# A change to a kernel

A Trainium2 kernel in raw Bass. Each change is traced through the code before it is run; then its result is given, and at the end why.

## The inputs

From the reference program:

~~~python
kernel_name = 'mk_cond_seq_d4_seqx_r4_36b2bd'
~~~

The reference program's inputs, by name, type and shape:

~~~text
x: float32 [64, 64, 256]
cond_256: float32 [64, 64]
L0_cond_norm_w: float32 [256, 64]
L0_cond_up_w: float32 [2048, 256]
L0_cond_down_w: float32 [256, 1024]
L1_cond_attn_gamma_w: float32 [256, 64]
L1_cond_attn_beta_w: float32 [256, 64]
L1_cond_W_q: float32 [256, 256]
L1_cond_W_k: float32 [256, 256]
L1_cond_W_v: float32 [256, 256]
L1_cond_W_o: float32 [256, 256]
L1_cond_attn_alpha_w: float32 [256, 64]
L1_cond_ffn_gamma_w: float32 [256, 64]
L1_cond_ffn_beta_w: float32 [256, 64]
L1_cond_gate_w: float32 [1024, 256]
L1_cond_hidden_w: float32 [1024, 256]
L1_cond_out_w: float32 [256, 1024]
L1_cond_out_b: float32 [256]
L1_cond_ffn_alpha_w: float32 [256, 64]
L2_cond_weight: float32 [256]
L2_cond_bias: float32 [256]
L2_cond_lin_w: float32 [256, 64]
L2_cond_lin_b: float32 [256]
L3_cond_Wd: float32 [128, 256]
L3_cond_bd: float32 [128]
L3_cond_Wu: float32 [256, 128]
L3_cond_bu: float32 [256]
L3_cond_Wdd: float32 [32768, 64]
L3_cond_bdd: float32 [32768]
L3_cond_Wdu: float32 [32768, 64]
L3_cond_bdu: float32 [32768]
~~~

## The kernel

This version passes the check below. Parts that the changes do not touch are left out, as marked.

~~~python
from contextlib import ExitStack
import numpy as np
import concourse.bass as bass
from concourse import mybir
F32 = mybir.dt.float32
F32R = mybir.dt.float32r
BF16 = mybir.dt.bfloat16
I32 = mybir.dt.int32
ALU = mybir.AluOpType
ACT = mybir.ActivationFunctionType
AX = mybir.AxisListType
P = 128
NB, L, D = 64, 64, 256
C = 64
FF = 1024
BN = 128
DC = D // P
FC = FF // P
TILES = NB * L // P
# ... lines 20 to 23 left out
SCORE_SCALE = (16 / 256) ** 0.5
C_NORM, C_AG, C_AB, C_AA, C_FG, C_FB, C_FA, C_LIN = range(8)
def wait(eng, sem, value):
    if isinstance(value, int) and value <= 0:
        return
    eng.wait_ge(sem, value)
def exists(index, count):
    return not isinstance(index, int) or 0 <= index < count
def at(index, size=1):
    if isinstance(index, int):
        return slice(index, index + size)
# ... lines 35 to 43 stand in the diff
    for n in range(blocks - peeled, blocks + after):
        body(n, n % 2)
def three_pass(tensor, out, stationary, moving, start, stop):
    (s_hi, s_lo), (m_hi, m_lo) = stationary, moving
    tensor.matmul(out, s_hi, m_hi, start=start, stop=False)
    tensor.matmul(out, s_hi, m_lo, start=False, stop=False)
    return tensor.matmul(out, s_lo, m_hi, start=False, stop=stop)
def build(nc, x, cond_t, cond_w, vectors, masks, w_up, w_down, w_attn, w_ffn, w_hyper, w_base, out):
    scratch = nc.dram_tensor("adapter_weights", (P, HYPER), F32, kind="Internal").ap()
    x_tiles = x.rearrange("(i p) d -> p i d", p=P)
    out_tiles = out.rearrange("(i p) d -> p i d", p=P)
    with ExitStack() as whole:
        def sem(name):
            return whole.enter_context(nc.semaphore(name))
        def sbuf(stack, name, shape, dtype=F32):
            return stack.enter_context(nc.sbuf_tensor(name, shape, dtype))
        def psum(stack, name, shape, dtype=F32):
            return stack.enter_context(nc.psum_tensor(name, shape, dtype))
        X = sbuf(whole, "X", [P, TILES, D])
        ident = sbuf(whole, "ident", [P, P])
        vec = sbuf(whole, "vec", [P, 11])
        out_b, l2_w, l2_b, lin_b, b_up = (vec[:, 2 * i:2 * i + 2] for i in range(5))
        b_down = vec[:, 10:11]
        mask = sbuf(whole, "mask", [P, 2])
        CT = sbuf(whole, "CT", [P, 8, DC, NB])
        l2_w2 = sbuf(whole, "l2_w2", [P, DC])
        sumsq = sbuf(whole, "sumsq", [P, TILES])
        rstd = sbuf(whole, "rstd", [P, TILES])
        mean = sbuf(whole, "mean", [P, TILES])
        var = sbuf(whole, "var", [P, TILES])
        newton = sbuf(whole, "newton", [P, 3, TILES])
        stats = sbuf(whole, "stats", [P, TILES, 6])
        base = sbuf(whole, "base", [P, 2, D])
        w_scale = sbuf(whole, "w_scale", [P, 1])
        warm = sbuf(whole, "warm", [P, 1])
        neg_magic = sbuf(whole, "neg_magic", [P, 1])
        wb_hi = sbuf(whole, "wb_hi", [P, 4, 2, D], F32R)
        wb_lo = sbuf(whole, "wb_lo", [P, 4, 2, D], F32R)
        rsqrt_step = sem("rsqrt_step")
        rsqrt_count = [0]
        def rsqrt_all(dve, source, scale, eps):
            half_i, nh, y = newton[:, 0].bitcast(I32), newton[:, 1], newton[:, 2]
            t = newton[:, 0]
            def step(ins):
                rsqrt_count[0] += 1
                ins.then_inc(rsqrt_step, 1)
                dve.wait_ge(rsqrt_step, rsqrt_count[0])
            step(dve.tensor_scalar(y, source, scale, eps, ALU.mult, ALU.add))
            step(dve.tensor_scalar(half_i, y.bitcast(I32), 1, None, ALU.logical_shift_right))
            step(dve.tensor_scalar(nh, y, -0.5, None, ALU.mult))
            step(dve.tensor_scalar(y.bitcast(I32), half_i, -1.0, RSQRT_SEED, ALU.mult, ALU.add))
            for i in range(3):
                step(dve.tensor_tensor(t, y, y, ALU.mult))
                step(dve.tensor_tensor(t, t, nh, ALU.mult))
                step(dve.scalar_tensor_tensor(out=(rstd[:, :] if i == 2 else y), in0=t, scalar=1.5, in1=y,
                                              op0=ALU.add, op1=ALU.mult))
        scope_a = ExitStack()
        wa_hi = sbuf(scope_a, "wa_hi", [P, DC, 2 * FF], F32R)
        wa_lo = sbuf(scope_a, "wa_lo", [P, DC, 2 * FF], F32R)
# ... lines 103 to 123 stand in the diff
        s_zero, s_ident, s_ones, s_step = sem("s_zero"), sem("s_ident"), sem("s_ones"), sem("s_step")
# ... lines 125 to 142 stand in the diff
                pool.memset(ident[:, :], 0.0).then_inc(s_ident, 1)
                pool.memset(ones[:, :], 1.0).then_inc(s_ones, 1)
                pool.memset(neg_magic[:, :], -MAGIC).then_inc(s_ones, 1)
# ... lines 146 to 181 stand in the diff
                                        cond_in[:, :], start=True, stop=True)
                ins.then_inc(s_ct, 1)
                pe.wait_ge(s_ones, 2)
                pe.wait_ge(s_abs, 1)
# ... lines 186 to 192 stand in the diff
                    dve.wait_ge(s_step, steps[0])
                dve.wait_ge(down_ld, 16)
                dve.tensor_reduce(abs_sum[:, :], down_in[:, :], AX.X, ALU.add,
                                  apply_absolute_value=True).then_inc(s_abs, 1)
                dve.wait_ge(s_wsum, 1)
                step(dve.tensor_scalar(w_scale[:, :], mean_ps[:, 0:1], 1.0 / (D * FF), 1e-5, ALU.mult, ALU.max))
                step(dve.reciprocal(w_rec[:, :], w_scale[:, :]))
# ... lines 200 to 229 stand in the diff
            h = sbuf(s, "a_h", [P, DC, 512])
            h_hi = sbuf(s, "a_h_hi", [P, 2, DC, 512], F32R)
            h_lo = sbuf(s, "a_h_lo", [P, 2, DC, 512], F32R)
            gelu = sbuf(s, "a_gelu", [P, 2, 512])
            prod = sbuf(s, "a_prod", [P, 2, FF])
            quant = sbuf(s, "a_quant", [P, 2, FF])
            q_t = sbuf(s, "a_q_t", [P, 2, FC, P], BF16)
            absmax = sbuf(s, "a_absmax", [P, 2])
            q_step = sbuf(s, "a_q_step", [P, 2])
            q_inv = sbuf(s, "a_q_inv", [P, 2])
            y_scale = sbuf(s, "a_y_scale", [P, 4])
# ... lines 241 to 249 left out
            xn_ready, norm_turned, h_made, hi_made, lo_made = (
                sem("a_xn_ready"), sem("a_norm_turned"), sem("a_h_made"), sem("a_hi_made"), sem("a_lo_made"))
            up_done, gelu_done, prod_done, absmax_done, small_done, quant_done = (
                sem("a_up_done"), sem("a_gelu_done"), sem("a_prod_done"), sem("a_absmax_done"),
                sem("a_small_done"), sem("a_quant_done"))
            q_turned, qt_made, down_done, resid_done, sq_done = (
                sem("a_q_turned"), sem("a_qt_made"), sem("a_down_done"), sem("a_resid_done"), sem("a_sq_done"))
            hy_ld = [sem(f"a_hy_ld{i}") for i in range(2)]
            hy_st = [sem(f"a_hy_st{i}") for i in range(2)]
            hy_hi_made, hy_lo_made, hy_done, hy_ev_act, hy_ev_dve = (
                sem("a_hy_hi_made"), sem("a_hy_lo_made"), sem("a_hy_done"), sem("a_hy_ev_act"), sem("a_hy_ev_dve"))
            BLOCKS = TILES // 4
# ... lines 262 to 267 stand in the diff
                    def body(n, odd):
                        for t in range(4):
                            T = n * 4 + t
                            if exists(T, TILES):
                                load(T, t % 2)
                            if exists(T - 3, TILES):
                                wait(sp, hy_ev_act, T - 2)
                                wait(sp, hy_ev_dve, T - 2)
                                sp.dma_start(scratch[:, at((T - 3) * 1024, 1024)],
                                             hy_out[:, (t + 1) % 2]).then_inc(hy_st[(t + 1) % 2], 16)
                    pipeline(sp, 0, BLOCKS, 1, body)
                    for i in range(2):
                        sp.wait_ge(hy_st[i], 16 * TILES // 2)
                @block.gpsimd
                def _(pool):
                    def body(n, odd):
                        for t in range(4):
                            T = n * 4 + t
                            if exists(T, TILES):
                                pool.wait_ge(hy_hi_made, T + 1)
                                wait(pool, hy_done, 2 * (T - 1))
                                pool.tensor_tensor(hy_lo[:, t % 2], hy_in[:, t % 2], hy_hi[:, t % 2].bitcast(F32),
                                                   ALU.subtract).then_inc(hy_lo_made, 1)
                            if t == 2 and exists(n + 1, BLOCKS):
# ... lines 292 to 301 stand in the diff
                            if exists(T - 2, TILES):
                                wait(act, q_turned, T - 1)
                                wait(act, down_done, T - 3)
                                act.activation(q_t[:, t % 2], tr_ps[:, :, :].rearrange("p a (b c) -> p (a b) c", c=P),
                                               ACT.Identity, bias=neg_magic[:, 0:1]).then_inc(qt_made, 1)
                            if exists(T, TILES):
                                act.wait_ge(up_done, 2 * T + 1)
                                wait(act, prod_done, 2 * T - 1)
                                act.activation(gelu[:, 0], u_ps[:, 1], ACT.Gelu).then_inc(gelu_done, 1)
                                act.wait_ge(hy_ld[t % 2], (n * 2 + t // 2 + 1) * 16)
                                wait(act, hy_done, 2 * (T - 1))
                                wait(act, hy_lo_made, T - 1)
                                act.activation(hy_hi[:, t % 2], hy_in[:, t % 2], ACT.Identity).then_inc(hy_hi_made, 1)
                                act.wait_ge(up_done, 2 * T + 2)
                                wait(act, prod_done, 2 * T)
                                act.activation(gelu[:, 1], u_ps[:, 3], ACT.Gelu).then_inc(gelu_done, 1)
                            if exists(T - 1, TILES):
                                act.wait_ge(hy_done, 2 * (T - 1) + 1)
                                if exists(T - 3, TILES):
                                    act.wait_ge(hy_st[(t + 1) % 2], ((n * 4 + t - 1 - (t + 1) % 2) // 2 if isinstance(n, int)
                                                                     else n * 2 + (t - 1 - (t + 1) % 2) // 2) * 16)
                                act.activation(hy_out[:, (t + 1) % 2, 0:512], hy_ps[:, :], ACT.Copy,
                                               scale=0.1).then_inc(hy_ev_act, 1)
                            if t == 2 and exists(n + 1, BLOCKS):
                                wait(act, h_made, n + 2)
                                wait(act, up_done, 8 * n)
                                wait(act, lo_made, n)
                                act.activation(h_hi[:, 1 - odd], h[:, :, :], ACT.Identity).then_inc(hi_made, 1)
                            if exists(T - 3, TILES):
                                wait(act, resid_done, T - 2)
# ... lines 332 to 338 stand in the diff
                        for t in range(4):
                            T = n * 4 + t
                            if t == 0 and exists(n + 1, BLOCKS):
                                wait(dve, norm_turned, n + 1)
                                for i in range(4):
                                    tile = (n + 1) * 4 + i
                                    ins = dve.tensor_scalar(xn[:, i], X[:, at(tile)], rstd[:, at(tile)], None, ALU.mult)
                                ins.then_inc(xn_ready, 1)
                            if exists(T, TILES):
                                dve.wait_ge(gelu_done, 2 * T + 1)
                                wait(dve, quant_done, T - 1)
                                dve.tensor_tensor(prod[:, t % 2, 0:512], u_ps[:, 0], gelu[:, 0], ALU.mult).then_inc(prod_done, 1)
                            if t == 1 and exists(n + 1, BLOCKS):
                                dve.wait_ge(norm_turned, n + 2)
                                wait(dve, lo_made, n + 1)
                                for c in range(DC):
                                    ins = dve.tensor_tensor(
                                        h[:, c].rearrange("p (b l) -> p b l", l=L),
                                        tr_ps[:, c].rearrange("p (b l) -> p b l", l=L),
                                        CT[:, C_NORM, c, at((n + 1) * 8, 8)].unsqueeze(2).to_broadcast([P, 8, L]), ALU.mult)
                                ins.then_inc(h_made, 1)
                            if exists(T - 2, TILES):
                                wait(dve, down_done, T - 1)
                                dve.scalar_tensor_tensor(out=X[:, at(T - 2)], in0=y_ps[:, 0:D].unsqueeze(1),
                                                         scalar=y_scale[:, (t + 2) % 4:(t + 2) % 4 + 1], in1=X[:, at(T - 2)],
                                                         op0=ALU.mult, op1=ALU.add).then_inc(resid_done, 1)
                            if exists(T, TILES):
                                dve.wait_ge(gelu_done, 2 * T + 2)
                                dve.tensor_tensor(prod[:, t % 2, 512:FF], u_ps[:, 2], gelu[:, 1], ALU.mult).then_inc(prod_done, 1)
                                dve.wait_ge(prod_done, 2 * T + 2)
                                dve.tensor_reduce(absmax[:, t % 2:t % 2 + 1], prod[:, t % 2], AX.X, ALU.max,
                                                  apply_absolute_value=True).then_inc(absmax_done, 1)
                            if exists(T - 1, TILES):
                                dve.wait_ge(hy_done, 2 * (T - 1) + 2)
                                if exists(T - 3, TILES):
                                    dve.wait_ge(hy_st[(t + 1) % 2], ((n * 4 + t - 1 - (t + 1) % 2) // 2 if isinstance(n, int)
                                                                     else n * 2 + (t - 1 - (t + 1) % 2) // 2) * 16)
                                dve.tensor_scalar(hy_out[:, (t + 1) % 2, 512:1024], hy_ps[:, :], 0.1, None,
                                                  ALU.mult).then_inc(hy_ev_dve, 1)
                            if exists(T, TILES):
                                r = t % 2
                                dve.wait_ge(absmax_done, T + 1)
                                dve.tensor_scalar(q_step[:, r:r + 1], absmax[:, r:r + 1], 1e-5, 1.0 / 127.0,
                                                  ALU.max, ALU.mult).then_inc(small_done, 1)
                                dve.wait_ge(small_done, 2 * T + 1)
                                dve.reciprocal(q_inv[:, r:r + 1], q_step[:, r:r + 1]).then_inc(small_done, 1)
                                dve.tensor_tensor(y_scale[:, t:t + 1], q_step[:, r:r + 1], w_scale[:, :], ALU.mult)
                                dve.wait_ge(small_done, 2 * T + 2)
# ... lines 387 to 393 stand in the diff
                        wait(pe, prod_done, 2 * T - 1 + half)
                        if t == 0 and half == 0:
                            wait(pe, hi_made, n + 1)
                            wait(pe, lo_made, n + 1)
                        tok = slice(t * P, (t + 1) * P)
                        for which in range(2):
                            cols = slice(which * FF + half * 512, which * FF + half * 512 + 512)
                            for c in range(DC):
                                ins = three_pass(pe, u_ps[:, 2 * half + which],
                                                 (h_hi[:, odd, c, tok], h_lo[:, odd, c, tok]),
                                                 (wa_hi[:, c, cols], wa_lo[:, c, cols]), c == 0, c == DC - 1)
                        ins.then_inc(up_done, 1)
                    def hyper(T, t, half):
# ... lines 407 to 411 left out
                        cols = slice(half * 512, half * 512 + 512)
                        three_pass(pe, hy_ps[:, :], (hc_hi[:, :], hc_lo[:, :]),
                                   (hy_hi[:, t % 2, cols], hy_lo[:, t % 2, cols]), True, True).then_inc(hy_done, 1)
                    def body(n, odd):
                        for t in range(4):
                            T = n * 4 + t
                            if exists(T, TILES):
                                up(T, n, odd, t, 0)
                            if exists(T - 2, TILES):
# ... lines 421 to 432 left out
                            if exists(T - 1, TILES):
                                hyper(T - 1, t + 1, 0)
                            if exists(T, TILES):
                                up(T, n, odd, t, 1)
                            if exists(T - 1, TILES):
# ... lines 438 to 446 left out
                    pipeline(pe, 1, BLOCKS, 1, body)
        scope_a.close()
        if DEBUG == "A":
            return return_after_a(nc, X, out_tiles, whole)
        scope_bc = ExitStack()
        wc_hi = sbuf(scope_bc, "wc_hi", [P, 6 * FF], F32R)
        wc_lo = sbuf(scope_bc, "wc_lo", [P, 6 * FF], F32R)
        with ExitStack() as s:
            TOK = 256
            SEQ = TOK // L
            BLOCKS = NB // SEQ
# ... lines 458 to 479 left out
            PIECE = 6 * FF // BLOCKS
# ... lines 481 to 487 left out
            O_SUMS = slice(0, 4 * 34)
            xn_ready, norm_turned, hg_made, h_made, hi_made, lo_made = (
                sem("b_xn_ready"), sem("b_norm_turned"), sem("b_hg_made"), sem("b_h_made"), sem("b_hi_made"), sem("b_lo_made"))
            q_done, k_done, v_done = sem("b_q_done"), sem("b_k_done"), sem("b_v_done")
            q_hi_made, q_lo_made, k_hi_made, k_lo_made = sem("b_q_hi_made"), sem("b_q_lo_made"), sem("b_k_hi_made"), sem("b_k_lo_made")
            v_made = sem("b_v_made")
            km_in = [sem(f"b_km_in{i}") for i in range(2)]
            KM = 8 * 16
            score_done, max_done, shift_done, exp_done = sem("b_score_done"), sem("b_max_done"), sem("b_shift_done"), sem("b_exp_done")
            p_turned, pt_made, pv_done, recip_done, on_made = (
                sem("b_p_turned"), sem("b_pt_made"), sem("b_pv_done"), sem("b_recip_done"), sem("b_on_made"))
            o_turned, o_hi_made, o_lo_made = sem("b_o_turned"), sem("b_o_hi_made"), sem("b_o_lo_made")
            proj_done, yt_made, y_turned, resid_done, sq_done = (
                sem("b_proj_done"), sem("b_yt_made"), sem("b_y_turned"), sem("b_resid_done"), sem("b_sq_done"))
            v_init, wc_made_hi, wc_made_lo = sem("b_v_init"), sem("b_wc_hi"), sem("b_wc_lo")
            wc_ld = [sem(f"b_wc_ld{i}") for i in range(2)]
            v_in = [sem(f"b_v_in{i}") for i in range(2)]
            VM = 4 * 16
            with nc.Block() as block:
                @block.sync
                def _(sp):
                    sp.wait_ge(v_init, 5)
                    def body(n, odd):
                        nxt = 1 - odd
                        if exists(n, BLOCKS):
                            wait(sp, wc_made_lo, n - 1)
                            sp.dma_start(wc_in[:, odd], w_ffn[:, at(n * PIECE, PIECE)]).then_inc(wc_ld[odd], 16)
                        if exists(n + 1, BLOCKS):
                            for part, made, masked in ((k_hi, k_hi_made, km_hi), (k_lo, k_lo_made, km_lo)):
                                wait(sp, made, n + 2)
                                for j in range(4):
                                    rows = slice(32 * j, 32 * (j + 1))
                                    sp.dma_start(masked[rows, nxt, j].rearrange("p a b -> p (a b)").bitcast(F32),
                                                 part[rows, :, :].rearrange("p a b -> p (a b)").bitcast(F32)).then_inc(km_in[nxt], 16)
                            wait(sp, v_made, n + 2)
                            for half in range(2):
                                for j in range(2):
                                    sp.dma_start(v_bd[j * L:(j + 1) * L, nxt, half:SEQ:2, j, 0:16].rearrange("p i a b -> p i (a b)"),
                                                 v_raw[half * L:(half + 1) * L, :, j * P:(j + 1) * P]).then_inc(v_in[nxt], 16)
                    pipeline(sp, 1, BLOCKS, 0, body)
                @block.gpsimd
                def _(pool):
# ... lines 530 to 536 left out
                    def body(n, odd):
                        if exists(n + 2, BLOCKS):
# ... lines 539 to 541 left out
                            pool.tensor_tensor(h4, h4, CT[:, C_AB, :, seqs].unsqueeze(3).to_broadcast([P, DC, SEQ, L]),
                                               ALU.add).then_inc(h_made, 1)
                            wait(pool, hi_made, n + 3)
                            pool.tensor_tensor(h_lo[:, odd], h[:, :, :], h_hi[:, odd].bitcast(F32),
                                               ALU.subtract).then_inc(lo_made, 1)
                        if exists(n, BLOCKS):
                            wait(pool, wc_made_hi, n + 1)
                            pool.tensor_tensor(wc_lo[:, at(n * PIECE, PIECE)], wc_in[:, odd],
                                               wc_hi[:, at(n * PIECE, PIECE)].bitcast(F32), ALU.subtract).then_inc(wc_made_lo, 1)
                    pipeline(pool, 2, BLOCKS, 0, body)
                @block.scalar
                def _(act):
                    act.activation(warm[:, :], ident[:, 0:1], ACT.Exp)
                    def body(n, odd):
                        nxt = 1 - odd
                        for b in range(SEQ):
                            B = n * SEQ + b
                            if exists(B - 4, NB):
# ... lines 560 to 562 left out
                                act.activation(o_hi[:, nxt, :, b * L:(b + 1) * L], ot_ps[:, 0:P].rearrange("p (a l) -> p a l", l=L),
                                               ACT.Identity).then_inc(o_hi_made, 1)
                            if exists(B - 1, NB):
                                wait(act, p_turned, B)
                                wait(act, pv_done, B - 2)
                                act.activation(prob_t[:, (b + 1) % 2].rearrange("p a b -> p (a b)"), pt_ps[:, :],
                                               ACT.Identity).then_inc(pt_made, 1)
                            if exists(B, NB):
# ... lines 571 to 574 left out
                            if b == 3 and exists(n + 3, BLOCKS):
# ... lines 576 to 578 left out
                                for i in range(2):
                                    tile = (n + 3) * 2 + i
                                    ins = act.activation(xn[:, i:i + 1], X[:, at(tile)], ACT.Identity, scale=rstd[:, at(tile)])
                                ins.then_inc(xn_ready, 1)
                            if b == 0 and exists(n + 1, BLOCKS):
                                wait(act, k_done, n + 2)
                                wait(act, km_in[odd], of_parity(n, odd) * KM)
                                act.activation(k_hi[:, :, :].rearrange("p a b -> p (a b)"), g_ps[1][:, :], ACT.Identity).then_inc(k_hi_made, 1)
# ... lines 587 to 593 left out
                            if b == 2 and exists(n + 2, BLOCKS):
# ... lines 595 to 597 left out
                                act.activation(h_hi[:, odd], h[:, :, :], ACT.Identity).then_inc(hi_made, 1)
                            if b == 2 and exists(n + 1, BLOCKS):
                                wait(act, v_done, n + 2)
                                wait(act, v_in[odd], of_parity(n, odd) * VM)
                                act.activation(v_raw[:, :, :].rearrange("p a b -> p (a b)"), g_ps[1][:, :], ACT.Identity).then_inc(v_made, 1)
                            if b == 3 and exists(n - 2, BLOCKS):
                                wait(act, resid_done, n - 1)
                                wait(act, sq_done, n - 2)
                                for i in range(2):
                                    ins = act.activation(sq[:, i], X[:, at((n - 2) * 2 + i)], ACT.Square,
                                                         accum_out=sumsq[:, at((n - 2) * 2 + i)])
                                ins.then_inc(sq_done, 1)
                            if b == 3 and exists(n, BLOCKS):
                                wait(act, wc_ld[odd], of_parity(n, odd) * 16)
                                act.activation(wc_hi[:, at(n * PIECE, PIECE)], wc_in[:, odd], ACT.Identity).then_inc(wc_made_hi, 1)
                    pipeline(act, 3, BLOCKS, 2, body, peeled=4)
                @block.vector
                def _(dve):
                    def body(n, odd):
                        nxt = 1 - odd
                        for b in range(SEQ):
                            B = n * SEQ + b
                            if b == 1 and exists(n + 2, BLOCKS):
                                wait(dve, norm_turned, n + 3)
                                wait(dve, lo_made, n + 2)
                                dve.tensor_tensor(h[:, :, :].rearrange("p c (b l) -> p c b l", l=L),
                                                  tr_ps[:, :].rearrange("p (c b l) -> p c b l", c=DC, l=L),
                                                  CT[:, C_AG, :, at((n + 2) * SEQ, SEQ)].unsqueeze(3).to_broadcast([P, DC, SEQ, L]),
                                                  ALU.mult).then_inc(hg_made, 1)
                            if exists(B, NB):
# ... lines 628 to 630 left out
                                dve.tensor_reduce(s_max[:, b % 2], scores, AX.X, ALU.max).then_inc(max_done, 1)
                            if exists(B - 4, NB):
                                wait(dve, o_hi_made, B - 3)
                                dve.tensor_tensor(o_lo[:, nxt, :, b * L:(b + 1) * L], ot_ps[:, 0:P].rearrange("p (a l) -> p a l", l=L),
                                                  o_hi[:, nxt, :, b * L:(b + 1) * L].bitcast(F32), ALU.subtract).then_inc(o_lo_made, 1)
                            if exists(B, NB):
                                wait(dve, exp_done, B - 1)
                                wait(dve, max_done, B + 1)
                                dve.tensor_tensor(shifted[:, b % 2], scores, s_max[:, b % 2].unsqueeze(2).to_broadcast([P, 8, L]),
                                                  ALU.subtract).then_inc(shift_done, 1)
                            if b == 1 and exists(n + 1, BLOCKS):
                                wait(dve, k_hi_made, n + 2)
                                wait(dve, km_in[odd], of_parity(n, odd) * KM)
                                dve.tensor_tensor(k_lo[:, :, :].rearrange("p a b -> p (a b)"), g_ps[1][:, :],
                                                  k_hi[:, :, :].rearrange("p a b -> p (a b)").bitcast(F32), ALU.subtract).then_inc(k_lo_made, 1)
                            if b >= 2 and exists(n + 1, BLOCKS):
                                half = b - 2
                                wait(dve, q_hi_made, n + 2)
                                dve.scalar_tensor_tensor(out=q_lo[:, nxt, :, half], in0=g_ps[0][:, :].rearrange("p (a t) -> p a t", t=L),
                                                         scalar=mask[:, half:half + 1], in1=q_hi[:, nxt, :, half].bitcast(F32),
                                                         op0=ALU.mult, op1=ALU.subtract).then_inc(q_lo_made, 1)
# ... lines 652 to 656 left out
                            if b == 0 and exists(n - 2, BLOCKS):
                                wait(dve, proj_done, n - 1)
                                wait(dve, y_turned, n - 2)
                                dve.tensor_tensor(y_t[:, :, :].rearrange("p c (b l) -> p c b l", l=L),
                                                  tr_ps[:, :].rearrange("p (c b l) -> p c b l", c=DC, l=L),
                                                  CT[:, C_AA, :, at((n - 2) * SEQ, SEQ)].unsqueeze(3).to_broadcast([P, DC, SEQ, L]),
                                                  ALU.mult).then_inc(yt_made, 1)
                            if exists(B - 2, NB):
                                wait(dve, o_turned, B - 3)
                                wait(dve, recip_done, B - 1)
                                dve.tensor_tensor(o_norm[:, b % 2], sums[:, :, 0:16],
                                                  recip[:, b % 2].unsqueeze(2).to_broadcast([P, 8, 16]), ALU.mult).then_inc(on_made, 1)
                            if b == 2 and exists(n - 2, BLOCKS):
                                wait(dve, y_turned, n - 1)
                                xs = X[:, at((n - 2) * 2, 2)]
                                dve.tensor_tensor(xs, tr_ps[:, :].rearrange("p (i d) -> p i d", d=D), xs, ALU.add).then_inc(resid_done, 1)
# ... lines 673 to 770 left out
        with ExitStack() as s:
# ... lines 772 to 787 left out
            xn_ready, norm_turned, hg_made, h_made, hi_made, lo_made = (
                sem("c_xn_ready"), sem("c_norm_turned"), sem("c_hg_made"), sem("c_h_made"), sem("c_hi_made"), sem("c_lo_made"))
            up_done, silu_done, prod_done, act_hi_made, act_lo_made, down_done = (
                sem("c_up_done"), sem("c_silu_done"), sem("c_prod_done"), sem("c_act_hi_made"), sem("c_act_lo_made"), sem("c_down_done"))
            yt_made, y_turned, resid_done = sem("c_yt_made"), sem("c_y_turned"), sem("c_resid_done")
            with nc.Block() as block:
                @block.gpsimd
                def _(pool):
                    def body(n, odd):
                        if exists(n + 1, BLOCKS):
                            wait(pool, hi_made, n + 2)
                            pool.tensor_tensor(h_lo[:, 1 - odd], h[:, :, :], h_hi[:, 1 - odd].bitcast(F32),
                                               ALU.subtract).then_inc(lo_made, 1)
                    pipeline(pool, 1, BLOCKS, 0, body)
                @block.scalar
                def _(act):
                    act.activation(warm[:, :], ident[:, 0:1], ACT.Silu)
                    def body(n, odd):
                        for m in range(FC):
# ... lines 807 to 811 left out
                            if exists(M - 1, STEPS):
                                wait(act, prod_done, M)
                                wait(act, down_done, M - 4)
                                act.activation(act_hi[:, (m + 3) % 4], act_f[:, (m + 1) % 2], ACT.Identity).then_inc(act_hi_made, 1)
                            if m == 3 and exists(n + 1, BLOCKS):
# ... lines 817 to 819 left out
                                act.activation(h_hi[:, 1 - odd], h[:, :, :], ACT.Identity).then_inc(hi_made, 1)
                    pipeline(act, 1, BLOCKS, 1, body)
                @block.vector
                def _(dve):
                    rsqrt_all(dve, sumsq[:, :], 1.0 / D, 1e-6)
                    def body(n, odd):
                        for m in range(FC):
                            M = n * FC + m
                            if exists(M, STEPS):
# ... lines 829 to 831 left out
                                dve.tensor_tensor(act_f[:, m % 2], u_ps[:, 2 * (m % 2) + 1], silu[:, m % 2], ALU.mult).then_inc(prod_done, 1)
                            if exists(M - 1, STEPS):
                                wait(dve, act_hi_made, M)
                                dve.tensor_tensor(act_lo[:, (m + 3) % 4], act_f[:, (m + 1) % 2], act_hi[:, (m + 3) % 4].bitcast(F32),
                                                  ALU.subtract).then_inc(act_lo_made, 1)
# ... lines 837 to 842 left out
                            if m == 2 and exists(n + 1, BLOCKS):
# ... lines 844 to 847 left out
                                dve.tensor_tensor(h4, tr_ps[:, :, :].rearrange("p c (b l) -> p c b l", l=L),
                                                  CT[:, C_FG, :, seqs].unsqueeze(3).to_broadcast([P, DC, SEQ, L]), ALU.mult).then_inc(hg_made, 1)
                                wait(dve, hg_made, n + 2)
                                dve.tensor_tensor(h4, h4, CT[:, C_FB, :, seqs].unsqueeze(3).to_broadcast([P, DC, SEQ, L]),
                                                  ALU.add).then_inc(h_made, 1)
# ... lines 853 to 861 left out
                            if m == 4 and exists(n - 1, BLOCKS):
                                wait(dve, y_turned, n)
                                xs = X[:, at((n - 1) * 4, 4)]
                                dve.tensor_tensor(xs, tr_ps[:, :, :].rearrange("p a (i d) -> p (a i) d", d=D), xs, ALU.add).then_inc(resid_done, 1)
# ... lines 866 to 872 left out
                def _(pe):
                    def body(n, odd):
                        for m in range(FC):
                            M = n * FC + m
                            cols = slice(m * P, (m + 1) * P)
# ... lines 878 to 916 left out
        with ExitStack() as s:
# ... lines 918 to 931 left out
            w_ld = [sem(f"d_w_ld{i}") for i in range(2)]
            stored = [sem(f"d_stored{i}") for i in range(2)]
            stat_step, wd_made, wu_made = sem("d_stat_step"), sem("d_wd_made"), sem("d_wu_made")
            xn_ready, norm_turned, xt_made, down_done, relu_done, up_done, yt_made, y_turned, res_made = (
                sem("d_xn_ready"), sem("d_norm_turned"), sem("d_xt_made"), sem("d_down_done"), sem("d_relu_done"),
                sem("d_up_done"), sem("d_yt_made"), sem("d_y_turned"), sem("d_res_made"))
            with nc.Block() as block:
                @block.sync
                def _(sp):
                    def body(n, odd):
                        if exists(n, BLOCKS):
                            wait(sp, down_done, n - 1)
# ... lines 944 to 946 left out
                            wait(sp, up_done, n - 1)
                            sp.dma_start(wu[:, odd], scratch[at(NB + n * SEQ, SEQ), :].rearrange("b (p f) -> p b f", p=P)).then_inc(w_ld[odd], 16)
                        if exists(n - 2, BLOCKS):
                            wait(sp, res_made, n - 1)
                            sp.dma_start(out_tiles[:, at((n - 2) * 4, 4), :], result[:, odd]).then_inc(stored[odd], 16)
                    pipeline(sp, 0, BLOCKS, 2, body)
                    for i in range(2):
                        sp.wait_ge(stored[i], 16 * BLOCKS // 2)
                LOADS = (SEQ + 1) * 16
                @block.gpsimd
                def _(pool):
                    def body(n, odd):
                        if exists(n, BLOCKS):
                            wait(pool, w_ld[odd], ((n - odd) // 2 + 1 if isinstance(n, int) else (n - odd) // 2 + 1) * LOADS)
                            pool.tensor_tensor(wu[:, odd], wu[:, odd], base[:, 1].unsqueeze(1).to_broadcast([P, SEQ, D]),
                                               ALU.add).then_inc(wu_made, 1)
# ... lines 963 to 978 left out
                def _(dve):
                    steps = [0]
                    def step(ins):
                        steps[0] += 1
                        ins.then_inc(stat_step, 1)
                        dve.wait_ge(stat_step, steps[0])
# ... lines 985 to 992 left out
                    def body(n, odd):
                        if exists(n + 1, BLOCKS):
# ... lines 995 to 1002 left out
                            dve.tensor_tensor(wd[:, nxt], wd[:, nxt], base[:, 0].unsqueeze(1).to_broadcast([P, SEQ, D]),
                                              ALU.add).then_inc(wd_made, 1)
# ... lines 1005 to 1060 left out
def return_after_a(nc, X, out_tiles, whole):
    done = whole.enter_context(nc.semaphore("dbg_done"))
    with nc.Block() as block:
        @block.sync
        def _(sp):
            sp.dma_start(out_tiles, X[:, :, :]).then_inc(done, 16)
            sp.wait_ge(done, 16)
def kernel(**inputs):
# ... lines 1069 to 1073 left out
    cond_w = np.concatenate([i["L0_cond_norm_w"], i["L1_cond_attn_gamma_w"], i["L1_cond_attn_beta_w"],
                             i["L1_cond_attn_alpha_w"], i["L1_cond_ffn_gamma_w"], i["L1_cond_ffn_beta_w"],
                             i["L1_cond_ffn_alpha_w"], i["L2_cond_lin_w"]]).T
    vectors = np.concatenate([i["L1_cond_out_b"].reshape(DC, P), i["L2_cond_weight"].reshape(DC, P),
# ... lines 1078 to 1080 left out
    masks = np.stack([(row % 32 // 16 == half) * SCORE_SCALE for half in range(2)], 1).astype(np.float32)
# ... lines 1082 to 1084 left out
    w_attn = np.stack([chunked(w) for w in (wq, wk, wv)] + [wo], 1)
# ... lines 1086 to 1089 left out
    w_base = np.stack([chunked(i["L3_cond_Wd"].T).reshape(P, D), chunked(i["L3_cond_bdd"].reshape(BN, D).T).reshape(P, D),
# ... lines 1091 to 1103 left out
~~~

## The check

Each version is built for the chip and then run in the instruction-level simulator with its race detector on. The run must end, and the outputs must be finite and agree with the reference within bounds. A version can fail by a data race, a semaphore race, a deadlock, NaN or inf, wrong values, a read of memory that it has not written, or a refusal by the build. The simulator fills memory that was never written with NaN and refuses most reads of bytes that still belong to an earlier tile.

## Change 1, to the kernel above

~~~diff
--- before.py
+++ after.py
@@ -35,9 +35,11 @@
     return bass.ds(index, size)
 def of_parity(n, odd):
     return (n - odd) // 2 + 1
-def pipeline(eng, before, blocks, after, body, peeled=2):
+def pipeline(eng, before, blocks, after, body, peeled=2, once=None):
     for n in range(-before, 2):
         body(n, n % 2)
+    if once:
+        once()
     with eng.Fori(1, (blocks - peeled) // 2) as pair:
         for odd in range(2):
             body(pair * 2 + odd, odd)
@@ -103,21 +105,22 @@
         wd_q = sbuf(scope_a, "wd_q", [P, FC, D], BF16)
         hc_hi = sbuf(scope_a, "hc_hi", [P, P], F32R)
         hc_lo = sbuf(scope_a, "hc_lo", [P, P], F32R)
+        attn_in = sbuf(scope_a, "attn_in", [P, 4 * 2 * D])
+        base_in = sbuf(scope_a, "base_in", [P, 4, D])
         setup = ExitStack()
         up_in = sbuf(setup, "up_in", [P, DC, 2 * FF])
         down_in = sbuf(setup, "down_in", [P, FC * D])
-        attn_in = sbuf(setup, "attn_in", [P, 4 * 2 * D])
         cond_in = sbuf(setup, "cond_in", [C, NB])
         cond2 = sbuf(setup, "cond2", [P, P])
         condw_in = sbuf(setup, "condw_in", [C, 8 * D])
-        base_in = sbuf(setup, "base_in", [P, 4, D])
-        square = sbuf(setup, "square", [P, 2, D])
+        square_a = sbuf(setup, "square_a", [P, 4, D])
+        square_v = sbuf(setup, "square_v", [P, 4, D])
         ones = sbuf(setup, "ones", [P, P])
         abs_sum = sbuf(setup, "abs_sum", [P, 1])
         w_rec = sbuf(setup, "w_rec", [P, 1])
         ct_ps = psum(setup, "ct_ps", [P, 8, DC, NB])
         mean_ps = psum(setup, "mean_ps", [P, 512])
-        small_in, cond2_in, base_ld = sem("small_in"), sem("cond2_in"), sem("base_ld")
+        small_in, vec_in, cond2_in, base_ld = sem("small_in"), sem("vec_in"), sem("cond2_in"), sem("base_ld")
         x_in = [sem(f"x_in{i}") for i in range(4)]
         up_ld = [sem(f"up_ld{i}") for i in range(4)]
         down_ld, attn_ld = sem("down_ld"), sem("attn_ld")
@@ -125,18 +128,21 @@
         s_ct, s_abs, s_wsum, s_sq, s_sqd, s_hi, s_tanh = (
             sem("s_ct"), sem("s_abs"), sem("s_wsum"), sem("s_sq"), sem("s_sqd"), sem("s_hi"), sem("s_tanh"))
         XG = TILES // 4
+        table_steps = [0]
+        wb_made = sem("wb_made")
         with nc.Block() as block:
             @block.sync
             def _(sp):
-                for src, dst in ((cond_t, cond_in), (cond_w, condw_in), (vectors, vec), (masks, mask)):
-                    sp.dma_start(dst[:, :], src).then_inc(small_in, 16)
+                sp.dma_start(cond_in[:, :], cond_t).then_inc(small_in, 16)
+                sp.dma_start(condw_in[:, :], cond_w).then_inc(small_in, 16)
+                sp.wait_ge(s_zero, 1)
+                for h in range(2):
+                    sp.dma_start(cond2[h * C:(h + 1) * C, h * NB:(h + 1) * NB], cond_t).then_inc(cond2_in, 16)
+                for src, dst in ((vectors, vec), (masks, mask)):
+                    sp.dma_start(dst[:, :], src).then_inc(vec_in, 16)
                 for g in range(4):
                     cols = slice(g * FF // 2, (g + 1) * FF // 2)
                     sp.dma_start(up_in[:, :, cols], w_up[:, :, cols]).then_inc(up_ld[g], 16)
-                sp.wait_ge(s_zero, 1)
-                for h in range(2):
-                    sp.dma_start(cond2[h * C:(h + 1) * C, h * NB:(h + 1) * NB], cond_t).then_inc(cond2_in, 16)
-                sp.dma_start(base_in[:, :, :], w_base).then_inc(base_ld, 16)
             @block.gpsimd
             def _(pool):
                 pool.memset(cond2[:, :], 0.0).then_inc(s_zero, 1)
@@ -146,36 +152,37 @@
                 pool.wait_ge(s_ident, 1)
                 pool.affine_select(out=ident[:, :], in_=ident[:, :], compare_op=ALU.not_equal, fill=1.0,
                                    base=0, pattern=[[-1, P]], channel_multiplier=1).then_inc(s_ident, 1)
-                pool.wait_ge(s_hi, 6)
-                pool.tensor_tensor(wb_lo[:, :, :, :].rearrange("p a b c -> p (a b c)"), attn_in[:, :],
-                                   wb_hi[:, :, :, :].rearrange("p a b c -> p (a b c)").bitcast(F32), ALU.subtract)
+                pool.wait_ge(s_hi, 1)
+                pool.tensor_tensor(hc_lo[:, :], cond2[:, :], hc_hi[:, :].bitcast(F32), ALU.subtract)
+                for g in range(4):
+                    cols = slice(g * FF // 2, (g + 1) * FF // 2)
+                    pool.wait_ge(s_hi, g + 2)
+                    pool.tensor_tensor(wa_lo[:, :, cols], up_in[:, :, cols], wa_hi[:, :, cols].bitcast(F32), ALU.subtract)
             @block.scalar
             def _(act):
                 act.dma_start(down_in[:, :], w_down).then_inc(down_ld, 16)
                 for g in range(4):
                     act.dma_start(X[:, g * XG:(g + 1) * XG, :], x_tiles[:, g * XG:(g + 1) * XG, :]).then_inc(x_in[g], 16)
-                act.dma_start(attn_in[:, :], w_attn).then_inc(attn_ld, 16)
                 act.wait_ge(cond2_in, 32)
                 act.activation(hc_hi[:, :], cond2[:, :], ACT.Identity).then_inc(s_hi, 1)
                 for g in range(4):
+                    for i in range(g * XG // 2, (g + 1) * XG // 2):
+                        act.wait_ge(x_in[g], 16)
+                        if i >= 4:
+                            act.wait_ge(s_sq, i - 3)
+                        act.activation(square_a[:, i % 4], X[:, 2 * i], ACT.Square,
+                                       accum_out=sumsq[:, 2 * i:2 * i + 1]).then_inc(s_sq, 1)
                     cols = slice(g * FF // 2, (g + 1) * FF // 2)
                     act.wait_ge(up_ld[g], 16)
                     act.activation(wa_hi[:, :, cols], up_in[:, :, cols], ACT.Identity).then_inc(s_hi, 1)
+                act.wait_ge(vec_in, 32)
                 act.wait_ge(s_ct, 1)
                 for c in range(DC):
                     act.activation(CT[:, C_LIN, c], ct_ps[:, C_LIN, c], ACT.Tanh, bias=lin_b[:, c:c + 1]).then_inc(s_tanh, 1)
-                for i in range(TILES // 2):
-                    act.wait_ge(x_in[2 * i // XG], 16)
-                    if i:
-                        act.wait_ge(s_sq, i)
-                    act.activation(square[:, 0], X[:, 2 * i], ACT.Square,
-                                   accum_out=sumsq[:, 2 * i:2 * i + 1]).then_inc(s_sq, 1)
-                act.wait_ge(attn_ld, 16)
-                act.activation(wb_hi[:, :, :, :].rearrange("p a b c -> p (a b c)"), attn_in[:, :],
-                               ACT.Identity).then_inc(s_hi, 1)
+                act.activation(warm[:, :], neg_magic[:, :], ACT.Gelu)
             @block.tensor
             def _(pe):
-                pe.wait_ge(small_in, 64)
+                pe.wait_ge(small_in, 32)
                 for i in range(8):
                     for c in range(DC):
                         ins = pe.matmul(ct_ps[:, i, c], condw_in[:, i * D + c * P:i * D + (c + 1) * P],
@@ -186,7 +193,7 @@
                 pe.matmul(mean_ps[:, 0:1], ones[:, :], abs_sum[:, :], start=True, stop=True).then_inc(s_wsum, 1)
             @block.vector
             def _(dve):
-                steps = [0]
+                steps = table_steps
                 def step(ins):
                     steps[0] += 1
                     ins.then_inc(s_step, 1)
@@ -200,30 +207,19 @@
                 step(dve.tensor_scalar(down_in[:, :], down_in[:, :], w_rec[:, 0:1], MAGIC, ALU.mult, ALU.add))
                 step(dve.tensor_scalar(down_in[:, :], down_in[:, :], MAGIC, 1.0, ALU.subtract, ALU.min))
                 step(dve.tensor_scalar(wd_q[:, :, :].rearrange("p a b -> p (a b)"), down_in[:, :], -1.0, None, ALU.max))
-                dve.wait_ge(s_hi, 1)
-                step(dve.tensor_tensor(hc_lo[:, :], cond2[:, :], hc_hi[:, :].bitcast(F32), ALU.subtract))
-                for g in range(4):
-                    cols = slice(g * FF // 2, (g + 1) * FF // 2)
-                    dve.wait_ge(s_hi, g + 2)
-                    step(dve.tensor_tensor(wa_lo[:, :, cols], up_in[:, :, cols], wa_hi[:, :, cols].bitcast(F32), ALU.subtract))
+                for i in range(TILES // 2):
+                    dve.wait_ge(x_in[(2 * i + 1) // XG], 16)
+                    if i >= 4:
+                        dve.wait_ge(s_sqd, i - 3)
+                    dve.tensor_tensor_reduce(out=square_v[:, i % 4], in0=X[:, 2 * i + 1], in1=X[:, 2 * i + 1], scale=1.0,
+                                             scalar=0.0, op0=ALU.mult, op1=ALU.add,
+                                             accum_out=sumsq[:, 2 * i + 1:2 * i + 2]).then_inc(s_sqd, 1)
+                dve.wait_ge(s_sqd, TILES // 2)
+                dve.wait_ge(s_sq, TILES // 2)
+                rsqrt_all(dve, sumsq[:, :], 1.0 / D, 1e-6)
                 dve.wait_ge(s_tanh, 2)
                 step(dve.tensor_copy(CT[:, 0:C_LIN], ct_ps[:, 0:C_LIN]))
                 step(dve.tensor_scalar(CT[:, C_NORM], CT[:, C_NORM], 1.0, None, ALU.add))
-                for c in range(DC):
-                    step(dve.tensor_scalar(CT[:, C_LIN, c], CT[:, C_LIN, c], l2_b[:, c:c + 1], l2_w[:, c:c + 1], ALU.add, ALU.mult))
-                    step(dve.tensor_scalar(CT[:, C_LIN, c], CT[:, C_LIN, c], l2_b[:, c:c + 1], None, ALU.add))
-                step(dve.tensor_tensor(l2_w2[:, :], l2_w, l2_w, ALU.mult))
-                dve.wait_ge(base_ld, 16)
-                for i in range(2):
-                    step(dve.scalar_tensor_tensor(out=base[:, i], in0=base_in[:, 2 * i + 1], scalar=0.1,
-                                                  in1=base_in[:, 2 * i], op0=ALU.mult, op1=ALU.add))
-                for i in range(TILES // 2):
-                    dve.wait_ge(x_in[(2 * i + 1) // XG], 16)
-                    step(dve.tensor_tensor_reduce(out=square[:, 1], in0=X[:, 2 * i + 1], in1=X[:, 2 * i + 1], scale=1.0,
-                                                  scalar=0.0, op0=ALU.mult, op1=ALU.add,
-                                                  accum_out=sumsq[:, 2 * i + 1:2 * i + 2]))
-                dve.wait_ge(s_sq, TILES // 2)
-                rsqrt_all(dve, sumsq[:, :], 1.0 / D, 1e-6)
         setup.close()
         with ExitStack() as s:
             xn = sbuf(s, "a_xn", [P, 4, D])
@@ -262,6 +258,8 @@
             with nc.Block() as block:
                 @block.sync
                 def _(sp):
+                    sp.dma_start(attn_in[:, :], w_attn).then_inc(attn_ld, 16)
+                    sp.dma_start(base_in[:, :, :], w_base).then_inc(base_ld, 16)
                     def load(T, r):
                         wait(sp, hy_lo_made, T - 1)
                         sp.dma_start(hy_in[:, r], w_hyper[:, at(T * 1024, 1024)]).then_inc(hy_ld[r], 16)
@@ -292,10 +290,14 @@
                                 wait(pool, hi_made, n + 2)
                                 pool.tensor_tensor(h_lo[:, 1 - odd], h[:, :, :], h_hi[:, 1 - odd].bitcast(F32),
                                                    ALU.subtract).then_inc(lo_made, 1)
-                    pipeline(pool, 1, BLOCKS, 0, body)
+                    def split_attention_weights():
+                        pool.wait_ge(wb_made, 1)
+                        for i in range(4):
+                            pool.tensor_tensor(wb_lo[:, i].rearrange("p b c -> p (b c)"), attn_in[:, i * DC * D:(i + 1) * DC * D],
+                                               wb_hi[:, i].rearrange("p b c -> p (b c)").bitcast(F32), ALU.subtract)
+                    pipeline(pool, 1, BLOCKS, 0, body, once=split_attention_weights)
                 @block.scalar
                 def _(act):
-                    act.activation(warm[:, :], neg_magic[:, :], ACT.Gelu)
                     def body(n, odd):
                         for t in range(4):
                             T = n * 4 + t
@@ -332,7 +334,11 @@
                                 wait(act, sq_done, T - 4)
                                 act.activation(sq[:, (t + 1) % 2], X[:, at(T - 3)], ACT.Square,
                                                accum_out=sumsq[:, at(T - 3)]).then_inc(sq_done, 1)
-                    pipeline(act, 1, BLOCKS, 1, body)
+                    def split_attention_weights():
+                        act.wait_ge(attn_ld, 16)
+                        act.activation(wb_hi[:, :, :, :].rearrange("p a b c -> p (a b c)"), attn_in[:, :],
+                                       ACT.Identity).then_inc(wb_made, 1)
+                    pipeline(act, 1, BLOCKS, 1, body, once=split_attention_weights)
                 @block.vector
                 def _(dve):
                     def body(n, odd):
@@ -387,7 +393,20 @@
                                 wait(dve, q_turned, T - 1)
                                 dve.tensor_scalar(quant[:, r], prod[:, r], q_inv[:, r:r + 1], MAGIC,
                                                   ALU.mult, ALU.add).then_inc(quant_done, 1)
-                    pipeline(dve, 1, BLOCKS, 1, body)
+                    def finish_tables():
+                        def step(ins):
+                            table_steps[0] += 1
+                            ins.then_inc(s_step, 1)
+                            dve.wait_ge(s_step, table_steps[0])
+                        for c in range(DC):
+                            step(dve.tensor_scalar(CT[:, C_LIN, c], CT[:, C_LIN, c], l2_b[:, c:c + 1], l2_w[:, c:c + 1], ALU.add, ALU.mult))
+                            step(dve.tensor_scalar(CT[:, C_LIN, c], CT[:, C_LIN, c], l2_b[:, c:c + 1], None, ALU.add))
+                        step(dve.tensor_tensor(l2_w2[:, :], l2_w, l2_w, ALU.mult))
+                        dve.wait_ge(base_ld, 16)
+                        for i in range(2):
+                            step(dve.scalar_tensor_tensor(out=base[:, i], in0=base_in[:, 2 * i + 1], scalar=0.1,
+                                                          in1=base_in[:, 2 * i], op0=ALU.mult, op1=ALU.add))
+                    pipeline(dve, 1, BLOCKS, 1, body, once=finish_tables)
                 @block.tensor
                 def _(pe):
                     def up(T, n, odd, t, half):
~~~

### Trace

1. The hunks, in order.
 - `pipeline` gains `once=None`, called after the static trips n = -before..1 and before `Fori`.
 - Allocation: `attn_in` and `base_in` move to `scope_a`; `square` becomes `square_a` and `square_v`, four slots each; `vec_in` is new.
 - Sync: `small_in` carries two DMAs, `vec_in` two; the `cond2` DMAs move up and the `base_in` DMA leaves.
 - Pool: the `wb_lo` split leaves; the `hc_lo` and `wa_lo` splits arrive, on `s_hi`.
 - ACT: `attn_in` load and `wb_hi` leave; squares are interleaved per group; a `vec_in` wait is added; the warm Gelu on `neg_magic` arrives.
 - PE: `small_in` wait 64 becomes 32.
 - DVE: the `hc_lo`/`wa_lo` work leaves, squares use `s_sqd`, `rsqrt_all` moves earlier, the table tail leaves.
 - Phase A: sync loads `attn_in` and `base_in`; pool, ACT and DVE each get a `once` function; the warm Gelu is removed there.

2. Space. The whole-kernel tensors come to about 57,544 bytes per partition. The printed `scope_a` tensors are 16384 + 16384 + 4096 + 512 + 512 + 8192 + 4096 = 50,176. Setup adds about 42 KB, and the printed phase A tensors about 49 KB plus the hyper buffers, which their use suggests are near 35 KB. The worst sum is near 192 KB in decimal, against about 208 KiB usable (212,992 bytes). The margin is over 20 KB, so space does not decide.

3. Input semaphores. `small_in` gets 16 + 16 = 32, and `pe.wait_ge(small_in, 32)` is the full count for `cond_in` and `condw_in`, which are all the first matmuls read. `vec_in` also gets 32, and ACT waits for 32 before `bias=lin_b[:, c:c + 1]`. The `cond2` DMAs follow `sp.wait_ge(s_zero, 1)`, so the memset comes first. These close on full counts.

4. Split work on Pool. ACT raises `s_hi` to 1 after `hc_hi`, then to 2, 3, 4, 5 for g = 0..3. Pool waits for 1 and then `g + 2` = 2..5, so it never asks for the old 6. `cond2` and `up_in` are covered through ACT's waits on `cond2_in` and `up_ld[g]`. The operands are all SBUF, which Pool can reach. There is no increment after `wa_lo`, but the block ends before phase A. The first `up` also waits on `lo_made`, which Pool raises later in its own queue.

5. Squares. XG = 8, so g = 0 does i = 0..3, g = 1 does 4..7, g = 3 does 12..15. At i = 4 the slot is 0 and `act.wait_ge(s_sq, i - 3)` waits for 1, the completion of i = 0. At i = 15 slot 3 waits for 12, the completion of i = 11. Tile 2i lies in group g, so `x_in[g]` covers it. DVE does the same on `s_sqd`, with tile 2i+1 and group (2i+1)//8. Before `rsqrt_all`, `s_sqd` and `s_sq` both reach 16, covering all 32 columns of `sumsq`. This closes.

6. The `once` functions. `table_steps` is one list shared by both DVE `step` definitions, so the `s_step` numbers go on across the blocks without repeating. Each semaphore wait has one engine that increments it. `attn_ld` gets 16 from sync at the head of phase A, ACT waits for it, then raises `wb_made`, and Pool waits for 1. No cycle arises: the two DMAs wait for nothing. `base_ld` is waited before `base_in` is read. `CT[:, C_LIN]`, `base` and `l2_w2` are for the last phase, and apart from the moved table work itself phase A's printed CT read uses `C_NORM`.

7. The moved warm activation. `act.activation(warm[:, :], neg_magic[:, :], ACT.Gelu)` now stands at the end of the setup stream of ACT. Its input is written by `pool.memset(neg_magic[:, :], -MAGIC).then_inc(s_ones, 1)` in the same block. Does any wait of ACT cover that memset? `cond2_in` leads back through sync to `s_zero` only. That is raised by the `cond2` memset, which stands before the memsets of `ident`, `ones` and `neg_magic`; it says nothing about later Pool instructions.

8. The remaining waits of ACT: `x_in[g]` and `up_ld[g]` are loads, with nothing from Pool after `s_zero`. `s_sq` is ACT's own. `vec_in` again comes after `s_zero` only. `s_ct` comes from PE, whose code reads `ins.then_inc(s_ct, 1)` and only afterwards `pe.wait_ge(s_ones, 2)`. The matmuls that raise `s_ct` were gated on `small_in` alone. So `s_ct` does not carry the knowledge of `s_ones`.

9. Could the long ACT stream in front make this safe? It makes the memset very likely finished in time, so the value is written rather than NaN. Time is not order, however: the Trainium skill's architecture page says engines run in parallel and synchronize only through semaphores, and that unsynchronized access to the same memory is a hazard. Before the change the instruction opened the phase A block, past the end of the block holding the memset. That boundary no longer stands between write and read.

10. That `warm` is a scratch value does not remove the read of `neg_magic`. The write on Pool and the read on ACT have no chain between them on any schedule.

11. Remaining places. The later `bias=neg_magic[:, 0:1]` in phase A is in the next block, as before. `warm` has no other writer in the setup block. DVE's `CT` copy waits for `s_tanh` 2, which follows PE's `s_ct`. None of these adds a fault.

12. Weighing: the counts, the slots and the space hold. The one unordered pair is the `neg_magic` memset on Pool against the moved Gelu warm-up on ACT, with ACT never waiting on `s_ones`. The values would come out right, so the forecast is that the race detector stops the version with a data race on `neg_magic`.

Verdict before the run: it fails with a data race (chance of passing: 6 in 100).

### Result

The version failed with a data race.

~~~text
RaceCondition: Single-core race (core 0)
READ(neg_magic) without proper synchronization with prior op WRITE(neg_magic) which is Pool instruction #8, but this READ is only synchronized with Pool instructions through #5.
Prior Instruction I-68 :  PL Memset out=[dt.float32@neg_magic_set:[[1, 128], [1, 1]]] mode=Const constant=3409969152  update:S[s_ones]++1
Current Instruction I-148 : ACT Activation out=[dt.float32@warm_set:[[1, 128], [1, 1]]] in=[dt.float32@neg_magic_set:[[1, 128], [1, 1]], 0, 1, 0] func=ActivationFunctionType.Gelu 
~~~

## Trying a fix

Step 7 found this fault. I-68, Pool instruction #8, is the `neg_magic` memset with its `s_ones` increment; I-148 is the moved Gelu on ACT, ordered with Pool only through #5. ACT needs `s_ones` at 2, since `ones` raises it first.

~~~diff
--- before.py
+++ after.py
@@ -180,4 +180,5 @@
                 for c in range(DC):
                     act.activation(CT[:, C_LIN, c], ct_ps[:, C_LIN, c], ACT.Tanh, bias=lin_b[:, c:c + 1]).then_inc(s_tanh, 1)
+                act.wait_ge(s_ones, 2)
                 act.activation(warm[:, :], neg_magic[:, :], ACT.Gelu)
             @block.tensor
~~~

The count 2 is the full total of `s_ones`, so the wait puts the Gelu after the `neg_magic` memset. PE already waits for the same count. Both memsets stand before every Pool wait on ACT's `s_hi`, so no cycle arises, and no memory is added. The remaining risk is a second fault in the moved squares or tables that the first race hid; the trace closes their counts, so passing is likely. Chance of passing: 91 in 100.

The patched version passed the check.

The pass confirms that ordering the Gelu behind both `s_ones` increments clears the race and that no other fault showed; the patched version was not run on a chip. The patch cures the fault and keeps the warm-up in the setup block. It gives up only ACT's freedom to reach that line before Pool's memsets end. Putting the activation back at the head of phase A would also mend it, but takes back that move.

## Why change 1 failed

The deciding rule, from the Trainium skill's architecture page, is that engines are ordered only through semaphores. In the passing kernel the boundary between the setup block and phase A protected the read.

On a chip the missing order is real, but the printed code only ever writes `warm`, and the later `bias=neg_magic[:, 0:1]` stands in the next block. A stale read would likely change no output (not run; some lines are left out).

The trace in hindsight. The forecast was right, and by the reported cause. Steps 7 and 8 decided it and hold: step 7 found that `cond2_in` leads back to Pool only through `s_zero`, and step 8 excluded `s_ct` as a path to `s_ones`.

Step 2's hyper-buffer figure and step 6's account of where `CT[:, C_LIN]`, `base` and `l2_w2` are used rest in part on left-out lines; the two reads of `base` in the last phase are printed. Step 9's "very likely finished in time" is a guess about timing that the message does not test. The patched version passes with one added wait, so under this check the doubts on space, on the square slots and on the `once` functions are closed too.

To carry over. When an instruction moves from a later block into the block where another engine writes its operand, find a wait on the engine that runs the moved instruction that covers that write, directly or through other engines. A wait that leads back only to an earlier instruction of the writing engine does not cover it, even when the result is only scratch.
